# A change to a kernel

A Trainium2 kernel in raw Bass. Each change is traced through the code before it is run; then its result is given, and at the end why.

## The inputs

The reference program's inputs, by name, type and shape:

~~~text
x: float32 [16, 512, 128]
adj: float32 [16, 512, 512]
L0_gnn_weight: float32 [128, 128]
L0_gnn_bias: float32 [128]
L0_ffn_Wr: float32 [128, 8]
L0_ffn_br: float32 [8]
L0_ffn_ln_g: float32 [8, 128]
L0_ffn_ln_b: float32 [8, 128]
L0_ffn_W1: float32 [8, 128, 512]
L0_ffn_b1: float32 [8, 512]
L0_ffn_W2: float32 [8, 512, 128]
L0_ffn_b2: float32 [8, 128]
~~~

## The kernel

This version passes the check below. Parts that the changes do not touch are left out, as marked.

~~~python
import concourse.bass as bass
from concourse import mybir
from contextlib import ExitStack
FP32 = mybir.dt.float32
FP32R = mybir.dt.float32r
BF16 = mybir.dt.bfloat16
I32 = mybir.dt.int32
ALU = mybir.AluOpType
ACT = mybir.ActivationFunctionType
AX = mybir.AxisListType
P = 128
J = 4
TILE = J * P
LN_EPS = 1e-5
BIG = 3.0e38
def build(nc, x, adj, gnn_w, gnn_b, wr, br, ln_g, ln_b, w1, b1, w2, b2, out):
    B, N, D = x.shape
    E = wr.shape[1]
    H = w1.shape[2]
    Q = N // P
    HC = H // P
    K = 2
    TOK = B * N
    UNITS = B // 2
    UT = 2 * Q
    TILES = (TOK * K - E) // TILE + E
    REGION = TOK + TILE
    DUMMY = E * REGION
    RW = D + 2
    BW = HC + 1
    NS = 6
    MAXT = TOK // TILE
    MAGIC = 0x5F3759DF
    ctx = ExitStack()
    with ctx:
        def sb(name, shape, dt=FP32, stack=ctx):
            return stack.enter_context(nc.sbuf_tensor(name, shape, dt))
        def sem(name):
            return ctx.enter_context(nc.semaphore(name))
        sorted_rows = nc.dram_tensor("sorted_rows", [DUMMY + TILE, RW], FP32, kind="Internal").ap()
        ident = sb("ident", [P, P])
        before = sb("before", [P, P], BF16)
        ones = sb("ones", [P, P], BF16)
        ones_row = sb("ones_row", [1, P], FP32R)
        warm = sb("warm", [P, 1])
        prefer_low = sb("prefer_low", [P, E])
        region_of = sb("region_of", [P, E])
        iota_i = sb("iota_i", [P, 64], I32)
        wg_sb = sb("wg_sb", [P, D])
        wr_sb = sb("wr_sb", [P, E])
        br_sb = sb("br_sb", [P, E])
        VR = E * HC + 3 * E
        vecs = sb("vecs", [VR, P])
        vecT = sb("vecT", [P, VR])
        gcol = vecT[:, E * HC:E * HC + E]
        bcol = vecT[:, E * HC + E:E * HC + 2 * E]
        b2col = vecT[:, E * HC + 2 * E:VR]
        pad_tile = sb("pad_tile", [P, J, RW])
        x_all = sb("x_all", [P, B, Q, D])
        w1pack = sb("w1pack", [P, E, 2, H], FP32R)
        w2pack = sb("w2pack", [P, E, 2, HC * D], FP32R)
        bpack = sb("bpack", [P, E, BW])
        tab_e = sb("tab_e", [1, TILES], I32)
        tab_row = sb("tab_row", [1, TILES], I32)
        tab_pad = sb("tab_pad", [1, E], I32)
        tab_land = sb("tab_land", [1, TILES], I32)
        part_a = ExitStack()
        def sa(name, shape, dt=FP32):
            return sb(name, shape, dt, part_a)
        adj_sb = [sa(f"adj_sb{g}", [P, Q, N]) for g in range(2)]
        adjT = [sa(f"adjT{g}", [P, Q, N]) for g in range(2)]
# ... lines 72 to 80 left out
        arg = sa("arg", [P, 3, UT])
        half_bits = sa("half_bits", [P, 3, UT], I32)
        guess = sa("guess", [P, 3, UT])
        newton_a = sa("newton_a", [P, 3, UT])
# ... lines 85 to 87 left out
        shift = [sa(f"shift{u}", [P, 2, UT]) for u in range(2)]
        rows = [sa(f"rows{u}", [P, UT, K, RW]) for u in range(2)]
        slot = [sa(f"slot{u}", [P, K, UT], I32) for u in range(2)]
        lg = sa("lg", [P, UT, E])
        lg2 = sa("lg2", [P, UT, E])
# ... lines 93 to 95 left out
        onehot = sa("onehot", [P, K, UT, E])
        sel = sa("sel", [P, UT, E], BF16)
        place = sa("place", [P, K, UT, E])
        sel_sum = sa("sel_sum", [P, E])
        sel_before = sa("sel_before", [P, E], BF16)
        cnt, nt, one8, t_end, t_start, base_row = (
            sa(n, [1, E]) for n in ("cnt", "nt", "one8", "t_end", "t_start", "base_row"))
        thr = sa("thr", [1, MAXT])
        more = sa("more", [1, E, MAXT])
        tnum, tnum8, eid, real, row_a, row_b = (
            sa(n, [1, TILES]) for n in ("tnum", "tnum8", "eid", "real", "row_a", "row_b"))
        land_i = sa("land_i", [1, 2 * (TILES // 2 + 1)], I32)
        last_land, same, same_real = (sa(n, [1, TILES]) for n in ("last_land", "same", "same_real"))
        ge_end, ge_start, mine, mine_row = (
            sa(n, [1, TILES, E]) for n in ("ge_end", "ge_start", "mine", "mine_row"))
        bias_row = sa("bias_row", [1, Q * D])
        bias_hi = sa("bias_hi", [1, Q * D], FP32R)
        bias_lo = sa("bias_lo", [1, Q * D], FP32R)
        part_a.close()
        w1buf = [sb(f"w1buf{s}", [P, 2, H], FP32R) for s in range(2)]
        w2buf = [sb(f"w2buf{s}", [P, 2, HC * D], FP32R) for s in range(2)]
        bbuf = [sb(f"bbuf{s}", [P, BW]) for s in range(NS)]
        xt = [sb(f"xt{s}", [P, J, RW]) for s in range(NS)]
        x_hi = [sb(f"x_hi{s}", [P, TILE], FP32R) for s in range(2)]
        x_lo = [sb(f"x_lo{s}", [P, TILE], FP32R) for s in range(2)]
        h = sb("h", [P, HC, TILE])
        h_hi = [sb(f"h_hi{s}", [P, HC, TILE], FP32R) for s in range(2)]
        h_lo = [sb(f"h_lo{s}", [P, HC, TILE], FP32R) for s in range(2)]
        yT = sb("yT", [P, TILE])
        ys = [sb(f"ys{s}", [P, J, D]) for s in range(2)]
        result_row = [sb(f"result_row{s}", [P, J], I32) for s in range(2)]
        bank = [ctx.enter_context(nc.psum_tensor(f"bank{i}", [P, 512], FP32)) for i in range(8)]
        psT = [bank[0], bank[1]]
# ... lines 129 to 146 left out
        pool_const = sem("pool_const")
        dve_const = sem("dve_const")
# ... lines 149 to 151 left out
        dummy_written = sem("dummy_written")
# ... lines 153 to 177 left out
        table = sem("table")
        pads_written = sem("pads_written")
        w1_in = [sem(f"w1_in{s}") for s in range(2)]
        w2_in = [sem(f"w2_in{s}") for s in range(2)]
        xt_in = [sem(f"xt_in{s}") for s in range(NS)]
        xt_turned = sem("xt_turned")
        x_split = sem("x_split")
# ... lines 185 to 190 left out
        y_turned = sem("y_turned")
        ys_ready = sem("ys_ready")
        y_scattered = [sem(f"y_scattered{s}") for s in range(2)]
        x1_stored = sem("x1_stored")
        zeros_stored = sem("zeros_stored")
        SMALL = 4 * 16
        VECS = 4 * 16
        NORM = 20
        ROUTE = 23
        TABLE = 23
        POOL_CONST = 9
        DVE_CONST = 13
        def at(u, per, k=0, step=2):
            j, b = u
            return per * b + k if j is None else j * (step * per) + (per * b + k)
        def tat(t, per, k=0):
            return at(t, per, k, NS)
        def by_slot(t, per, slots):
            j, b = t
            r = per * (b // slots + 1)
            return r if j is None else j * (NS // slots * per) + r
        def unit_slot(u, per):
            j, b = u
            r = per * (b // 2 + 1)
            return r if j is None else j * per + r
        def off(u, d):
            return (u[0], u[1] + d)
        def number(u, step, scale=1, add=0):
            j, b = u
            n = scale * b + add
            return n if j is None else j * (step * scale) + n
        def cut(n, size=1):
            return slice(n, n + size) if isinstance(n, int) else bass.ds(n, size)
        def graph(u, g):
            return cut(number(u, 2, 2, g))
        def real_unit(u):
            return u[0] is not None or 0 <= u[1] < UNITS
        def first(u):
            return u[0] is None and u[1] == 0
        def early(eng, value):
            return value if isinstance(value, int) else eng.snap(eng.to_reg(value))
        def walk(eng, body, lo, hi, loop_lo, loop_hi):
            for b in range(lo, loop_lo):
                body((None, b))
            with eng.Fori(0, (loop_hi - loop_lo) // 2) as j:
                body((j, loop_lo))
                body((j, loop_lo + 1))
            for b in range(loop_hi, hi):
                body((None, b))
        HEAD = NS
        TURNS = (TILES - 2 * NS + 1) // NS
        def walk_tiles(eng, body):
            for b in range(HEAD):
                body((None, b))
            with eng.Fori(0, TURNS) as j:
                for b in range(NS):
                    body((j, HEAD + b))
            for b in range(HEAD + NS * TURNS, TILES):
                body((None, b))
        def real_tile(t):
            return t[0] is not None or 0 <= t[1] < TILES
# ... lines 252 to 256 left out
        def _(sp):
            def load_x(u):
                j, b = u
                if j is None:
                    src = x_g[:, 2 * b:2 * b + 2]
                else:
                    src = x_g[:, bass.ds(number(u, 2, 2), 2)]
                sp.dma_start(x_all[:, cut(number(u, 2, 2), 2)], src).then_inc(x_in[b % 2], 16)
            def load_adj(u, g):
                if not first(u):
                    sp.wait_ge(adj_turned, at(off(u, -1), UT, Q * g + Q))
                sp.dma_start(adj_sb[g][:, :, :], adj_g[cut(number(u, 2, 2, g))].rearrange("o p q m -> p (o q) m"))\
                    .then_inc(adj_loaded[g], 16)
            def load_raw(u):
                s = u[1] % 2
                if u[0] is not None or u[1] >= 2:
                    used_b1 = early(sp, at(off(u, -2), 1, 1))
                    sp.wait_ge(w_lo, at(off(u, -2), 2, 2))
                    sp.wait_ge(b1_done, used_b1)
                e = cut(number(u, 2))
                sp.dma_start(w1raw[s][:, :], w1[e].rearrange("o d h -> d (o h)")).then_inc(raw_in[s], 16)
                sp.dma_start(w2raw[s][:, :, :], w2[e].rearrange("o (c p) d -> p (o c) d", p=P)).then_inc(raw_in[s], 16)
            def store_x1(u):
                graphs = cut(number(u, 2, 2), 2)
                sp.dma_start(out_g[:, graphs], x_all[:, graphs]).then_inc(x1_stored, 16)
            load_x((None, 0))
# ... lines 283 to 285 left out
            sp.dma_start(wr_sb[:, :], wr).then_inc(small_loaded, 16)
            sp.dma_start(br_sb[:, :], br.partition_broadcast(P)).then_inc(small_loaded, 16)
            sp.dma_start(vecs[0:E * HC, :], b1.rearrange("e (c p) -> (e c) p", p=P)).then_inc(vecs_loaded, 16)
            for n, v in enumerate((ln_g, ln_b, b2)):
                sp.dma_start(vecs[E * HC + n * E:E * HC + (n + 1) * E, :], v).then_inc(vecs_loaded, 16)
            load_adj((None, 0), 1)
            load_x((None, 1))
            load_raw((None, 0))
            load_raw((None, 1))
            sp.wait_ge(dve_const, 3)
            sp.wait_ge(pool_const, POOL_CONST)
            sp.dma_start(out[TOK:TOK + TILE, :].rearrange("(p j) d -> p j d", j=J), pad_tile[:, :, 0:D]).then_inc(zeros_stored, 16)
            sp.dma_start(sorted_rows[DUMMY:DUMMY + TILE, :].rearrange("(p j) c -> p (j c)", j=J),
                         pad_tile[:, :, :].rearrange("p j c -> p (j c)")).then_inc(dummy_written, 16)
            def unit(u):
                if real_unit(off(u, 1)):
                    load_adj(off(u, 1), 0)
                if u[0] is not None or u[1] + 2 < UNITS:
                    sp.wait_ge(norm, at(u, NORM, 1))
                    load_x(off(u, 2))
                if real_unit(off(u, 1)):
                    load_adj(off(u, 1), 1)
                if not first(u) and real_unit(off(u, 1)):
                    load_raw(off(u, 1))
                if not first(u):
                    sp.wait_ge(x1_ready, at(off(u, -1), 2, 2))
                    store_x1(off(u, -1))
            walk(sp, unit, 0, UNITS, 1, UNITS - 3)
            sp.wait_ge(x1_ready, 2 * UNITS)
            store_x1((None, UNITS - 1))
            sp.wait_ge(table, TABLE)
            for e in range(E):
                row = sp.value_load(tab_pad[0:1, e:e + 1], min_val=0, max_val=DUMMY - TILE)
                sp.dma_start(sorted_rows[bass.ds(row, TILE), :].rearrange("(p j) c -> p (j c)", j=J),
                             pad_tile[:, :, :].rearrange("p j c -> p (j c)")).then_inc(pads_written, 16)
            def expert_of(t):
                return sp.value_load(tab_e[0:1, cut(number(t, NS))], min_val=0, max_val=E - 1)
            def row_of(t):
                return sp.value_load(tab_row[0:1, cut(number(t, NS))], min_val=0, max_val=DUMMY)
            def load_w(t, e, pack, buf, sems):
                s = t[1] % 2
                sp.dma_start(buf[s][:, :, :].rearrange("p a n -> p (a n)").bitcast(FP32),
                             pack[:, cut(e), :, :].rearrange("p o a n -> p (o a n)").bitcast(FP32)).then_inc(sems[s], 16)
            def load_rows(t, e, row):
                s = t[1] % NS
                sp.dma_start(xt[s][:, :, :].rearrange("p j c -> p (j c)"),
                             sorted_rows[bass.ds(row, TILE), :].rearrange("(p j) c -> p (j c)", j=J)).then_inc(xt_in[s], 16)
                sp.dma_start(bbuf[s][:, :], bpack[:, cut(e), :].rearrange("p o b -> p (o b)")).then_inc(xt_in[s], 16)
            sp.wait_ge(w_lo, 2 * UNITS)
            sp.wait_ge(b1_ready, UNITS)
            sp.wait_ge(rows_ready, 9 * UNITS)
            for b in range(2):
                e = expert_of((None, b))
                load_w((None, b), e, w1pack, w1buf, w1_in)
                load_w((None, b), e, w2pack, w2buf, w2_in)
            first_tiles = [(expert_of((None, b)), row_of((None, b))) for b in range(3)]
            for u in range(2):
                sp.wait_ge(scattered[u], UNITS // 2 * UT * K * 16)
            sp.wait_ge(dummy_written, 16)
            sp.wait_ge(pads_written, 16 * E)
            for b in range(3):
                load_rows((None, b), *first_tiles[b])
            e = first_tiles[2][0]
            sp.wait_ge(h_done, HC)
            load_w((None, 2), e, w1pack, w1buf, w1_in)
            def tile(t):
                if real_tile(off(t, 3)):
                    e3rd, row = expert_of(off(t, 3)), row_of(off(t, 3))
                    sp.wait_ge(h_done, tat(t, HC, 2 * HC))
                    load_w(off(t, 3), e3rd, w1pack, w1buf, w1_in)
                    if t[0] is not None or t[1] >= 3:
                        sp.wait_ge(ys_ready, tat(off(t, -3), 2, 2))
                    load_rows(off(t, 3), e3rd, row)
                if real_tile(off(t, 2)):
                    e2nd = expert_of(off(t, 2))
                    used_w2 = early(sp, tat(t, 1, 1))
                    sp.wait_ge(table, TABLE)
                    sp.wait_ge(y_done, used_w2)
                    load_w(off(t, 2), e2nd, w2pack, w2buf, w2_in)
            walk_tiles(sp, tile)
        @block.scalar
        def _(act):
            act.wait_ge(dve_const, 1)
            act.activation(warm[:, :], ones[:, 0:1], ACT.Exp).then_inc(table_in, 1)
            act.wait_ge(table_in, 1)
            act.activation(warm[:, :], ones[:, 0:1], ACT.Identity).then_inc(table_in, 1)
            act.wait_ge(table_in, 2)
            def norm_x(u, g):
                p = u[1] % 2
                ready = early(act, at(u, NORM, NORM))
                act.wait_ge(pool_const, 1)
                act.wait_ge(norm, ready)
                if not first(u):
                    used = early(act, at(off(u, -1), 2, g + 1))
                    act.wait_ge(pool_const, 1)
                    act.wait_ge(g_done, used)
                for q in range(Q):
# ... lines 383 to 385 left out
            def norm_z(u, g):
                p = u[1] % 2
                ready = early(act, at(off(u, 2), NORM, NORM))
                act.wait_ge(pool_const, 1)
                act.wait_ge(norm, ready)
                if not first(u):
                    used = early(act, at(off(u, -1), 2, g + 1))
                    act.wait_ge(pool_const, 1)
                    act.wait_ge(z_turned, used)
                for q in range(Q):
# ... lines 396 to 398 left out
            def copy_adjT(u, g):
                if not first(u):
                    act.wait_ge(g_done, at(off(u, -1), 2, g + 1))
                for r in range(Q):
                    act.wait_ge(adj_turned, at(u, UT, g * Q + r + 1))
                    act.activation(adjT[g][:, r, :], psT[r % 2][:, :], ACT.Copy).then_inc(adjT_ready, 1)
            def copy_gT(u, g):
                if not first(u):
                    act.wait_ge(w_done, at(off(u, -1), 2, g + 1))
                act.wait_ge(g_done, at(u, 2, g + 1))
                act.activation(gT[g][:, :], psG[:, :], ACT.Copy).then_inc(gT_ready, 1)
            def copy_zT(u, g):
                if not first(u):
                    act.wait_ge(l_done, at(off(u, -1), 2, g + 1))
                act.wait_ge(z_turned, at(u, 2, g + 1))
                act.activation(zT[g][:, :], psZ[:, :], ACT.Copy).then_inc(zT_ready, 1)
            def exp_gap(u):
                act.wait_ge(route, at(u, ROUTE, 9))
                act.activation(e2[:, :], gap[:, :], ACT.Exp).then_inc(exp_ready, 1)
# ... lines 418 to 433 left out
            def unit(u):
                if real_unit(u):
                    if not first(u):
                        weights_hi(u)
                    copy_gT(u, 0)
                    copy_adjT(u, 1)
                    if first(u):
                        weights_hi(u)
                if real_unit(off(u, -2)):
                    exp_gap(off(u, -2))
                if real_unit(off(u, -1)):
                    norm_z(off(u, -1), 0)
                    norm_z(off(u, -1), 1)
                if real_unit(u):
                    copy_gT(u, 1)
                if real_unit(off(u, 1)):
                    copy_adjT(off(u, 1), 0)
                if real_unit(off(u, -1)):
                    copy_zT(off(u, -1), 0)
                if real_unit(off(u, 1)):
                    norm_x(off(u, 1), 0)
                if real_unit(off(u, -1)):
                    copy_zT(off(u, -1), 1)
                if real_unit(off(u, 1)):
                    norm_x(off(u, 1), 1)
# ... lines 459 to 476 left out
            def copy_yT(t):
                if t[0] is not None or t[1] >= 1:
                    act.wait_ge(y_turned, tat(t, 1))
                act.wait_ge(y_done, tat(t, 1, 1))
                act.activation(yT[:, :], psY[:, :], ACT.Identity, bias=bbuf[t[1] % NS][:, HC:HC + 1]).then_inc(yT_ready, 1)
            act.activation(warm[:, :], ones[:, 0:1], ACT.Gelu).then_inc(table_in, 1)
            act.wait_ge(table, TABLE)
            gelu((None, 0))
            def tile(t):
                if real_tile(off(t, 1)):
                    gelu(off(t, 1))
                copy_yT(t)
            walk_tiles(act, tile)
        @block.tensor
        def _(pe):
            def turn_adj(u, g, half):
                pe.wait_ge(adj_loaded[g], at(u, 16, 16))
                for r in (2 * half, 2 * half + 1):
                    if not (first(u) and g == 0 and r < 2):
                        pe.wait_ge(adjT_ready, at(u, UT, g * Q + r - 1))
                    for q in range(Q):
                        last = nc.tensor.transpose(psT[r % 2][:, q * P:(q + 1) * P], adj_sb[g][:, q, r * P:(r + 1) * P], ident[:, :])
                    last.then_inc(adj_turned, 1)
            def aggregate(u, g):
                pe.wait_ge(xn_ready, at(u, UT, Q * (g + 1)))
                pe.wait_ge(adjT_ready, at(u, UT, Q * (g + 1)))
                if not (first(u) and g == 0):
                    pe.wait_ge(gT_ready, at(u, 2, g))
                for r in range(Q):
                    last = nc.tensor.matmul(psG[:, :], xn[g][:, r, :], adjT[g][:, r, :], start=(r == 0), stop=(r == Q - 1))
                last.then_inc(g_done, 1)
# ... lines 508 to 520 left out
            def turn_z(u, g):
                pe.wait_ge(z_ready, at(u, UT, Q * (g + 1)))
                if not (first(u) and g == 0):
                    pe.wait_ge(zT_ready, at(u, 2, g))
                for q in range(Q):
                    last = nc.tensor.transpose(psZ[:, q * P:(q + 1) * P], z[g][:, q, :], ident[:, :])
                last.then_inc(z_turned, 1)
            def logits(u, g):
                pe.wait_ge(zT_ready, at(u, 2, g + 1))
                if not first(u) and g == 0:
                    pe.wait_ge(route, at(off(u, -1), ROUTE, 1))
                for q in range(Q):
                    last = nc.tensor.matmul(psL[:, g * Q + q, :], zT[g][:, q * P:(q + 1) * P], wr_sb[:, :], start=True, stop=True)
                last.then_inc(l_done, 1)
# ... lines 535 to 545 left out
            def rank(u):
                pe.wait_ge(route, at(u, ROUTE, 14))
                nc.tensor.matmul(psR[:, :, :], before[:, :], sel[:, :, :], start=True, stop=False)
                nc.tensor.matmul(psR[:, :, :], ones[:, :], sel_before[:, :].unsqueeze(1).to_broadcast([P, UT, E]), start=False, stop=False)
                for t in range(UT - 1):
                    last = nc.tensor.matmul(psR[:, t + 1:UT, :], ones[:, :],
                                            sel[:, t:t + 1, :].to_broadcast([P, UT - 1 - t, E]), start=False, stop=(t == UT - 2))
                last.then_inc(rank_done, 1)
            def unit(u):
                if real_unit(u):
                    aggregate(u, 0)
                    turn_adj(u, 1, 0)
                    shift_bias(u)
                    turn_adj(u, 1, 1)
                if real_unit(off(u, -2)):
                    rank(off(u, -2))
                if real_unit(u):
                    project(u, 0)
                    aggregate(u, 1)
                if real_unit(off(u, 1)):
                    turn_adj(off(u, 1), 0, 0)
                    turn_adj(off(u, 1), 0, 1)
                if real_unit(off(u, -1)):
                    turn_z(off(u, -1), 0)
                if real_unit(u):
                    project(u, 1)
                if real_unit(off(u, -1)):
                    turn_z(off(u, -1), 1)
                    logits(off(u, -1), 0)
                    logits(off(u, -1), 1)
            pe.wait_ge(pool_const, POOL_CONST)
            turn_adj((None, 0), 0, 0)
            turn_adj((None, 0), 0, 1)
            pe.wait_ge(vecs_loaded, VECS)
            nc.tensor.transpose(psVec, vecs[:, :], ident[0:VR, 0:VR]).then_inc(vecs_turned, 1)
            pe.wait_ge(dve_const, DVE_CONST)
            walk(pe, unit, 0, UNITS + 2, 2, UNITS - 2)
            pe.wait_ge(route, ROUTE * UNITS)
            nc.tensor.matmul(psCnt, ones[:, :], sel_before[:, :], start=True, stop=True).then_inc(counted, 1)
            def turn_x(t):
                s = t[1] % NS
                pe.wait_ge(xt_in[s], by_slot(t, 32, NS))
                if t[0] is not None or t[1] >= 1:
                    pe.wait_ge(x_split, tat(t, 2))
                for i in range(J):
                    last = nc.tensor.transpose(psX[:, i * P:(i + 1) * P], xt[s][:, i, 0:D], ident[:, :])
                last.then_inc(xt_turned, 1)
            def up(t):
                p = t[1] % 2
                pe.wait_ge(w1_in[p], by_slot(t, 16, 2))
                pe.wait_ge(x_split, tat(t, 2, 2))
                for c in range(HC):
                    if t[0] is not None or t[1] >= 1:
                        pe.wait_ge(gelu_done, tat(off(t, -1), HC, c + 1))
                    hi, lo = (w1buf[p][:, a, c * P:(c + 1) * P] for a in range(2))
                    nc.tensor.matmul(psH[c][:, :], hi, x_hi[p][:, :], start=True, stop=False)
                    nc.tensor.matmul(psH[c][:, :], hi, x_lo[p][:, :], start=False, stop=False)
                    nc.tensor.matmul(psH[c][:, :], lo, x_hi[p][:, :], start=False, stop=True).then_inc(h_done, 1)
# ... lines 604 to 615 left out
            def turn_y(t):
                pe.wait_ge(yT_ready, tat(t, 1, 1))
                if t[0] is not None or t[1] >= 1:
                    pe.wait_ge(ys_ready, tat(t, 2))
                for i in range(J):
                    last = nc.tensor.transpose(psYt[:, i * P:(i + 1) * P], yT[:, i * P:(i + 1) * P], ident[:, :])
                last.then_inc(y_turned, 1)
            pe.wait_ge(table, 2)
            turn_x((None, 0))
            up((None, 0))
            turn_x((None, 1))
            def tile(t):
                if t[0] is None and t[1] == 1:
                    turn_y((None, 0))
                if real_tile(off(t, 1)):
                    up(off(t, 1))
                if real_tile(off(t, 2)):
                    turn_x(off(t, 2))
                if t[0] is not None or t[1] >= 2:
                    turn_y(off(t, -1))
                down(t)
            walk_tiles(pe, tile)
            turn_y((None, TILES - 1))
        @block.vector
        def _(dve):
            V = nc.vector
            V.memset(ones[:, :], 1.0).then_inc(dve_const, 1)
            V.memset(pad_tile[:, :, :], 0.0).then_inc(dve_const, 1)
            dve.wait_ge(dve_const, 1)
            V.tensor_copy(ones_row[:, :], ones[0:1, :]).then_inc(dve_const, 1)
            V.memset(sel_before[:, :], 0.0).then_inc(dve_const, 1)
            V.memset(one8[:, :], 1.0).then_inc(dve_const, 1)
            V.memset(stats[:, :, :, :], 1.0).then_inc(dve_const, 1)
            dve.wait_ge(pool_const, POOL_CONST)
            V.tensor_scalar(region_of[:, :], iota_i[:, 0:E], float(REGION), None, ALU.mult).then_inc(dve_const, 1)
            V.tensor_scalar(prefer_low[:, :], iota_i[:, 0:E], -1.0, float(E), ALU.mult, ALU.add).then_inc(dve_const, 1)
            V.tensor_scalar(thr[:, :], iota_i[0:1, 0:MAXT], float(TILE), None, ALU.mult).then_inc(dve_const, 1)
            V.tensor_copy(tnum[:, :], iota_i[0:1, 0:TILES]).then_inc(dve_const, 1)
            V.tensor_scalar(tnum8[:, :], iota_i[0:1, 0:TILES], float(TILE), float(-DUMMY), ALU.mult, ALU.add).then_inc(dve_const, 1)
            V.tensor_copy(last_land[:, :], land_i[:, 1:TILES + 1]).then_inc(dve_const, 1)
            V.memset(same[:, :], 0.0).then_inc(dve_const, 1)
            dve.wait_ge(dve_const, DVE_CONST)
            def stats_of_x(n):
                p = n[1] % 2
                dve.wait_ge(x_in[p], unit_slot(n, 16))
                if n[0] is not None or n[1] >= 1:
                    seen = early(dve, at(off(n, -1), NORM, NORM))
                    dve.wait_ge(dve_const, DVE_CONST)
                    dve.wait_ge(norm, seen)
                for t in range(UT):
                    V.bn_stats(stats[:, 1, t, :], x_all[:, graph(n, t // Q), t % Q, :].rearrange("p o d -> p (o d)"))\
                        .then_inc(stats_x, 1)
            def stats_of_x1(u):
                both_in = early(dve, at(u, 2, 2))
                dve.wait_ge(dve_const, DVE_CONST)
                dve.wait_ge(x1_ready, both_in)
                for t in range(UT):
                    V.bn_stats(stats[:, 0, t, :], x_all[:, graph(u, t // Q), t % Q, :].rearrange("p o d -> p (o d)"))\
                        .then_inc(stats_x1, 1)
            def per_tile(ap):
                return ap[:, :].unsqueeze(2).to_broadcast([P, UT, E])
            def per_expert(ap):
                return ap[:, :].unsqueeze(1).to_broadcast([P, UT, E])
            def norms_and_choice(n, norms, choice):
                p = n[1] % 2
# ... lines 681 to 683 left out
                if norms:
                    if real_unit(off(n, -2)):
                        dve.wait_ge(stats_x1, at(off(n, -2), UT, UT))
                    if real_unit(n):
                        dve.wait_ge(stats_x, at(n, UT, UT))
                    V.tensor_tensor(dif[:, :, :], stats[:, :, :, 1], stats[:, :, :, 4], ALU.subtract).then_inc(norm, 1)
                    V.tensor_tensor(spr[:, :, :], stats[:, :, :, 2], stats[:, :, :, 5], ALU.add).then_inc(norm, 1)
                    V.tensor_tensor(tot[:, :, :], stats[:, :, :, 1], stats[:, :, :, 4], ALU.add).then_inc(norm, 1)
# ... lines 692 to 718 left out
                if norms:
                    dve.wait_ge(norm, r(7))
                    V.tensor_scalar(half_bits[:, :, :], arg[:, :, :].bitcast(I32), 1, None, ALU.logical_shift_right).then_inc(norm, 1)
                if choice:
                    dve.wait_ge(route, c(5))
                    V.tensor_tensor(onehot[:, 0, :, :], kk1[:, :, :], per_tile(key1), ALU.is_equal).then_inc(route, 1)
                if norms:
                    dve.wait_ge(norm, r(8))
                    V.tensor_scalar(guess[:, :, :].bitcast(I32), half_bits[:, :, :], -1.0, float(MAGIC), ALU.mult, ALU.add).then_inc(norm, 1)
                if choice:
                    dve.wait_ge(route, c(6))
# ... lines 730 to 739 left out
                if choice:
                    dve.wait_ge(route, c(8))
                    V.tensor_tensor(gap[:, :], top2[:, :], top1[:, :], ALU.subtract).then_inc(route, 1)
                    V.tensor_tensor(eq2[:, :, :], lg2[:, :, :], per_tile(top2), ALU.is_equal).then_inc(route, 1)
                if norms:
# ... lines 745 to 780 left out
            def residual(u, g):
                dve.wait_ge(w_done, at(u, 2, g + 1))
                xs = x_all[:, graph(u, g), :, :].rearrange("p o q d -> p (o q d)")
                V.tensor_tensor(xs, psO[g][:, :], xs, ALU.add).then_inc(x1_ready, 1)
            def make_rows(u):
                p = u[1] % 2
                dve.wait_ge(norm, at(off(u, 2), NORM, NORM - 1))
                dve.wait_ge(rows_free, at(u, 1, 1))
                for t in range(UT):
                    V.tensor_scalar(rows[p][:, t, :, 0:D], x_all[:, graph(u, t // Q), t % Q, :].to_broadcast([P, K, D]),
                                    mean2[p][:, t:t + 1], rstd[p][:, 2, t:t + 1], ALU.subtract, ALU.mult).then_inc(rows_ready, 1)
                idx = rows[p][:, :, :, D:D + 1].bitcast(I32)
                V.tensor_scalar(idx, idx, 4.0 * N, None, ALU.add).then_inc(rows_ready, 1)
# ... lines 794 to 813 left out
            def weights_lo(u):
                s = u[1] % 2
                e = cut(number(u, 2))
                dve.wait_ge(w_hi, at(u, 3, 3))
                V.tensor_tensor(w1pack[:, e, 1, :].rearrange("p o h -> p (o h)"), w1g[:, :],
                                w1pack[:, e, 0, :].rearrange("p o h -> p (o h)").bitcast(FP32), ALU.subtract).then_inc(w_lo, 1)
                V.tensor_tensor(w2pack[:, e, 1, :].rearrange("p o h -> p (o h)"), w2raw[s][:, :, :].rearrange("p c d -> p (c d)"),
                                w2pack[:, e, 0, :].rearrange("p o h -> p (o h)").bitcast(FP32), ALU.subtract).then_inc(w_lo, 1)
            def fold_bias(u):
                dve.wait_ge(b1_done, at(u, 1, 1))
                V.tensor_tensor(bpack[:, cut(number(u, 2)), 0:HC].rearrange("p o c -> p (o c)"), psB1,
                                vecT[:, cut(number(u, 2, HC), HC)], ALU.add).then_inc(b1_ready, 1)
            def unit(u):
                if real_unit(off(u, -1)):
                    residual(off(u, -1), 1)
                    stats_of_x1(off(u, -1))
                norms_and_choice(off(u, 1), u[0] is not None or u[1] <= UNITS, real_unit(off(u, -2)))
                if real_unit(off(u, -2)):
                    make_rows(off(u, -2))
                if real_unit(off(u, -2)):
                    assign(off(u, -2))
                if real_unit(u):
                    residual(u, 0)
                    weights_lo(u)
                    fold_bias(u)
                if u[0] is not None or u[1] + 2 < UNITS:
                    stats_of_x(off(u, 2))
# ... lines 841 to 845 left out
            dve.wait_ge(bias_split, 1)
            V.tensor_tensor(bias_lo[:, :], bias_row[:, :], bias_hi[:, :].bitcast(FP32), ALU.subtract).then_inc(bias_split, 1)
            dve.wait_ge(vecs_turned, 1)
            V.tensor_copy(vecT[:, :], psVec).then_inc(vecT_ready, 1)
# ... lines 850 to 852 left out
            n = [0]
            def step(ins):
                n[0] += 1
                ins.then_inc(table, 1)
                dve.wait_ge(table, n[0])
            te = [1, TILES, E]
            dve.wait_ge(counted, 1)
            step(V.tensor_copy(cnt[:, :], psCnt[0:1, :]))
            step(V.tensor_tensor(base_row[:, :], cnt[:, :], region_of[0:1, :], ALU.add))
            step(V.tensor_copy(tab_pad[:, :], base_row[:, :]))
            step(V.tensor_tensor(more[:, :, :], cnt[:, :].unsqueeze(2).to_broadcast([1, E, MAXT]),
                                 thr[:, :].unsqueeze(1).to_broadcast([1, E, MAXT]), ALU.is_gt))
            step(V.tensor_reduce(nt[:, :], more[:, :, :], AX.X, ALU.add))
            step(V.tensor_tensor_scan(t_end[:, :], one8[:, :], nt[:, :], 0.0, ALU.mult, ALU.add))
            step(V.tensor_tensor(t_start[:, :], t_end[:, :], nt[:, :], ALU.subtract))
            step(V.tensor_tensor(ge_end[:, :, :], tnum[:, :].unsqueeze(2).to_broadcast(te), t_end[:, :].unsqueeze(1).to_broadcast(te), ALU.is_ge))
            step(V.tensor_tensor(ge_start[:, :, :], tnum[:, :].unsqueeze(2).to_broadcast(te), t_start[:, :].unsqueeze(1).to_broadcast(te), ALU.is_ge))
            step(V.tensor_tensor(mine[:, :, :], ge_start[:, :, :], ge_end[:, :, :], ALU.subtract))
            step(V.tensor_reduce(eid[:, :], ge_end[:, :, :], AX.X, ALU.add))
            step(V.tensor_scalar(tab_e[:, :], eid[:, :], float(E - 1), None, ALU.min))
            step(V.tensor_reduce(real[:, :], mine[:, :, :], AX.X, ALU.add))
            step(V.tensor_tensor(same[:, 1:TILES], eid[:, 1:TILES], eid[:, 0:TILES - 1], ALU.is_equal))
            step(V.tensor_tensor(same_real[:, :], same[:, :], real[:, :], ALU.mult))
            step(V.scalar_tensor_tensor(tab_land[:, :], same_real[:, :], float(-J * 16), last_land[:, :], ALU.mult, ALU.add))
            step(V.scalar_tensor_tensor(base_row[:, :], t_start[:, :], float(-TILE), region_of[0:1, :], ALU.mult, ALU.add))
            step(V.tensor_tensor(mine_row[:, :, :], mine[:, :, :], base_row[:, :].unsqueeze(1).to_broadcast(te), ALU.mult))
            step(V.tensor_reduce(row_a[:, :], mine_row[:, :, :], AX.X, ALU.add))
            step(V.tensor_tensor(row_b[:, :], real[:, :], tnum8[:, :], ALU.mult))
            step(V.tensor_tensor(row_a[:, :], row_a[:, :], row_b[:, :], ALU.add))
            step(V.tensor_scalar(row_b[:, :], row_a[:, :], float(DUMMY), None, ALU.add))
            step(V.tensor_copy(tab_row[:, :], row_b[:, :]))
            def split_x(t):
                p = t[1] % 2
                if t[0] is not None or t[1] >= 2:
                    dve.wait_ge(h_done, tat(off(t, -1), HC))
                dve.wait_ge(xt_turned, tat(t, 1, 1))
                V.tensor_copy(x_hi[p][:, :], psX[:, :]).then_inc(x_split, 1)
                dve.wait_ge(x_split, tat(t, 2, 1))
                V.tensor_tensor(x_lo[p][:, :], psX[:, :], x_hi[p][:, :].bitcast(FP32), ALU.subtract).then_inc(x_split, 1)
            def split_h(t, c):
                p = t[1] % 2
                if c == 0 and (t[0] is not None or t[1] >= 2):
                    dve.wait_ge(y_done, tat(off(t, -1), 1))
                if c < 2:
                    dve.wait_ge(hi_done, tat(t, 2, c + 1))
                else:
                    dve.wait_ge(gelu_done, tat(t, HC, c + 1))
                    V.tensor_copy(h_hi[p][:, c, :], h[:, c, :]).then_inc(h_split, 1)
                    dve.wait_ge(h_split, tat(t, 6, (3, 5)[c - 2]))
                V.tensor_tensor(h_lo[p][:, c, :], h[:, c, :], h_hi[p][:, c, :].bitcast(FP32), ALU.subtract).then_inc(h_split, 1)
            def finish(t):
                s, p = t[1] % NS, t[1] % 2
                if t[0] is not None or t[1] >= 2:
                    dve.wait_ge(y_scattered[p], by_slot(off(t, -2), J * 16, 2))
                V.tensor_copy(result_row[p][:, :], xt[s][:, :, D:D + 1].bitcast(I32).rearrange("p j o -> p (j o)"))\
                    .then_inc(ys_ready, 1)
                dve.wait_ge(y_turned, tat(t, 1, 1))
                V.tensor_tensor(ys[p][:, :, :], psYt[:, :].rearrange("p (j d) -> p j d", j=J),
                                xt[s][:, :, D + 1:D + 2].to_broadcast([P, J, D]), ALU.mult).then_inc(ys_ready, 1)
            split_x((None, 0))
            split_h((None, 0), 0)
            split_x((None, 1))
            for c in range(1, HC):
                split_h((None, 0), c)
            def tile(t):
                if real_tile(off(t, 1)):
                    split_h(off(t, 1), 0)
                if real_tile(off(t, 2)):
                    split_x(off(t, 2))
                if real_tile(off(t, 1)):
                    split_h(off(t, 1), 1)
                if t[0] is not None or t[1] >= 1:
                    finish(off(t, -1))
                if real_tile(off(t, 1)):
                    split_h(off(t, 1), 2)
                    split_h(off(t, 1), 3)
            walk_tiles(dve, tile)
            finish((None, TILES - 1))
        @block.gpsimd
        def _(pool):
            G = nc.gpsimd
            G.memset(ident[:, :], 0.0).then_inc(pool_const, 1)
            G.memset(before[:, :], 0.0).then_inc(pool_const, 1)
            pool.wait_ge(pool_const, 2)
            G.affine_select(out=ident[:, :], in_=ident[:, :], compare_op=ALU.not_equal, fill=1.0, base=0,
                            pattern=[[-1, P]], channel_multiplier=1).then_inc(pool_const, 1)
            G.affine_select(out=before[:, :], in_=before[:, :], compare_op=ALU.is_ge, fill=1.0, base=0,
                            pattern=[[-1, P]], channel_multiplier=1).then_inc(pool_const, 1)
            G.iota(iota_i[:, :], pattern=[[1, 64]], base=0, channel_multiplier=0).then_inc(pool_const, 1)
            for u in range(2):
                idx = rows[u][:, :, :, D:D + 1].bitcast(I32).rearrange("p t k o -> p t (k o)")
                G.iota(idx, pattern=[[P, UT], [0, K]], base=2 * N * (u - 2), channel_multiplier=1).then_inc(pool_const, 1)
            G.iota(land_i[:, :], pattern=[[J * 16, TILES // 2 + 1], [0, 2]], base=0, channel_multiplier=0).then_inc(pool_const, 1)
            pool.wait_ge(dve_const, 3)
            G.iota(pad_tile[:, :, D:D + 1].bitcast(I32).rearrange("p j o -> p (j o)"), pattern=[[1, J]], base=TOK,
                   channel_multiplier=J).then_inc(pool_const, 1)
            pool.sem_inc(rows_free, 2)
            def scatter(u):
                p = u[1] % 2
                slots_in = early(pool, at(u, ROUTE, 21))
                pool.wait_ge(pool_const, POOL_CONST)
                pool.wait_ge(route, slots_in)
                for t in range(UT):
                    for k in range(K):
                        G.indirect_dma_start(out=sorted_rows, out_offset=bass.IndirectOffsetOnAxis(ap=slot[p][:, k, t:t + 1], axis=0),
                                             in_=rows[p][:, t, k, :], in_offset=None,
                                             bounds_check=DUMMY - 1, oob_is_err=False).then_inc(scattered[p], 16)
                    if t == 2 and (u[0] is not None or u[1] >= 1):
                        pool.wait_ge(scattered[1 - p], unit_slot(off(u, -1), UT * K * 16))
                        pool.sem_inc(rows_free, 1)
            scatter((None, 0))
            with pool.Fori(0, UNITS // 2 - 1) as j:
                scatter((j, 1))
                scatter((j, 2))
            scatter((None, UNITS - 1))
            def send(t):
                p = t[1] % 2
                both_in = early(pool, tat(t, 2, 2))
                if t[0] is not None or t[1] >= 3:
                    landed = pool.value_load(tab_land[0:1, cut(number(t, NS))], min_val=J * 16, max_val=TILES * J * 16)
                elif t[1] >= 1:
                    landed = by_slot(off(t, -1), J * 16, 2)
                pool.wait_ge(pool_const, POOL_CONST)
                pool.wait_ge(ys_ready, both_in)
                if t[0] is not None or t[1] >= 1:
                    pool.wait_ge(y_scattered[1 - p], landed)
                for i in range(J):
                    G.indirect_dma_start(out=out,
                                         out_offset=bass.IndirectOffsetOnAxis(ap=result_row[p][:, i:i + 1], axis=0),
                                         in_=ys[p][:, i, :], in_offset=None, compute_op=ALU.add).then_inc(y_scattered[p], 16)
            pool.wait_ge(table, TABLE)
            pool.wait_ge(x1_stored, 16 * UNITS)
            pool.wait_ge(zeros_stored, 16)
            walk_tiles(pool, send)
            for s in range(2):
                pool.wait_ge(y_scattered[s], (TILES + 1 - s) // 2 * J * 16)
_INS = ['x', 'adj', 'L0_gnn_weight', 'L0_gnn_bias', 'L0_ffn_Wr', 'L0_ffn_br', 'L0_ffn_ln_g', 'L0_ffn_ln_b',
        'L0_ffn_W1', 'L0_ffn_b1', 'L0_ffn_W2', 'L0_ffn_b2']
def kernel(**inputs):
    import numpy as _np
    import concourse.bacc as _bacc
    from concourse import mybir as _mybir
    from concourse.bass_utils import run_bass_kernel_spmd as _run
    nc = _bacc.Bacc("TRN2", target_bir_lowering=False, num_devices=1)
    arrays, args = {}, []
    for name in _INS:
        a = _np.ascontiguousarray(inputs[name])
        arrays[f"in_{name}_dram"] = a
        args.append(nc.dram_tensor(f"in_{name}_dram", a.shape, _mybir.dt.from_np(a.dtype), kind="ExternalInput").ap())
    B, N, D = inputs["x"].shape
    out = nc.dram_tensor("out_dram", [B * N + TILE, D], _mybir.dt.float32, kind="ExternalOutput").ap()
    build(nc, *args, out)
    r = _run(nc, [arrays], core_ids=[0])
    return r.results[0]["out_dram"][0:B * N].reshape(B, N, D)
~~~

## The check

Each version is built for the chip and then run in the instruction-level simulator with its race detector on. The run must end, and the outputs must be finite and agree with the reference within bounds. A version can fail by a data race, a semaphore race, a deadlock, NaN or inf, wrong values, a read of memory that it has not written, or a refusal by the build. The simulator fills memory that was never written with NaN and refuses most reads of bytes that still belong to an earlier tile. The race detector takes semaphore waits and drains, with what follows from them, as order. Queue order serves between TensorE's matmuls and transposes, except in the row-tile case below; on another engine it does not order a compute instruction's write after an earlier compute instruction's read, whatever the distance. It also counts as data races, when nothing orders them, two engines on one PSUM bank and 32-partition quadrant, reads included; two matmuls from different row tiles of one tiling mode into one bank and quadrant; and two Pool instructions in which different Q7 cores both read or both write the same 16 partitions, the cores being counted from each operand's start partition. A wait on an engine's compute instruction covers its earlier compute instructions. Most reads of SBUF or PSUM bytes last written under another tensor's name are refused, padding included.

## Change 1, to the kernel above

~~~diff
--- before.py
+++ after.py
@@ -37,7 +37,7 @@
             return stack.enter_context(nc.sbuf_tensor(name, shape, dt))
         def sem(name):
             return ctx.enter_context(nc.semaphore(name))
-        sorted_rows = nc.dram_tensor("sorted_rows", [DUMMY + TILE, RW], FP32, kind="Internal").ap()
+        sorted_rows = nc.dram_tensor("sorted_rows", [DUMMY + 2 * TILE, RW], FP32, kind="Internal").ap()
         ident = sb("ident", [P, P])
         before = sb("before", [P, P], BF16)
         ones = sb("ones", [P, P], BF16)
@@ -55,7 +55,7 @@
         gcol = vecT[:, E * HC:E * HC + E]
         bcol = vecT[:, E * HC + E:E * HC + 2 * E]
         b2col = vecT[:, E * HC + 2 * E:VR]
-        pad_tile = sb("pad_tile", [P, J, RW])
+        pad_tile = [sb(f"pad_tile{k}", [P, J, RW]) for k in range(2)]
         x_all = sb("x_all", [P, B, Q, D])
         w1pack = sb("w1pack", [P, E, 2, H], FP32R)
         w2pack = sb("w2pack", [P, E, 2, HC * D], FP32R)
@@ -102,10 +102,11 @@
             sa(n, [1, E]) for n in ("cnt", "nt", "one8", "t_end", "t_start", "base_row"))
         thr = sa("thr", [1, MAXT])
         more = sa("more", [1, E, MAXT])
-        tnum, tnum8, eid, real, row_a, row_b = (
-            sa(n, [1, TILES]) for n in ("tnum", "tnum8", "eid", "real", "row_a", "row_b"))
+        tnum, row_less, eid, real, row_a, row_b = (
+            sa(n, [1, TILES]) for n in ("tnum", "row_less", "eid", "real", "row_a", "row_b"))
         land_i = sa("land_i", [1, 2 * (TILES // 2 + 1)], I32)
-        last_land, same, same_real = (sa(n, [1, TILES]) for n in ("last_land", "same", "same_real"))
+        dummy_i = sa("dummy_i", [1, 2 * (TILES // 2 + 1)], I32)
+        last_land, same, dummy_row = (sa(n, [1, TILES]) for n in ("last_land", "same", "dummy_row"))
         ge_end, ge_start, mine, mine_row = (
             sa(n, [1, TILES, E]) for n in ("ge_end", "ge_start", "mine", "mine_row"))
         bias_row = sa("bias_row", [1, Q * D])
@@ -197,9 +198,9 @@
         VECS = 4 * 16
         NORM = 20
         ROUTE = 23
-        TABLE = 23
-        POOL_CONST = 9
-        DVE_CONST = 13
+        TABLE = 22
+        POOL_CONST = 11
+        DVE_CONST = 15
         def at(u, per, k=0, step=2):
             j, b = u
             return per * b + k if j is None else j * (step * per) + (per * b + k)
@@ -292,11 +293,13 @@
             load_x((None, 1))
             load_raw((None, 0))
             load_raw((None, 1))
-            sp.wait_ge(dve_const, 3)
+            sp.wait_ge(dve_const, 4)
             sp.wait_ge(pool_const, POOL_CONST)
-            sp.dma_start(out[TOK:TOK + TILE, :].rearrange("(p j) d -> p j d", j=J), pad_tile[:, :, 0:D]).then_inc(zeros_stored, 16)
-            sp.dma_start(sorted_rows[DUMMY:DUMMY + TILE, :].rearrange("(p j) c -> p (j c)", j=J),
-                         pad_tile[:, :, :].rearrange("p j c -> p (j c)")).then_inc(dummy_written, 16)
+            for k in range(2):
+                sp.dma_start(out[TOK + k * TILE:TOK + (k + 1) * TILE, :].rearrange("(p j) d -> p j d", j=J), pad_tile[k][:, :, 0:D])\
+                    .then_inc(zeros_stored, 16)
+                sp.dma_start(sorted_rows[DUMMY + k * TILE:DUMMY + (k + 1) * TILE, :].rearrange("(p j) c -> p (j c)", j=J),
+                             pad_tile[k][:, :, :].rearrange("p j c -> p (j c)")).then_inc(dummy_written, 16)
             def unit(u):
                 if real_unit(off(u, 1)):
                     load_adj(off(u, 1), 0)
@@ -317,11 +320,11 @@
             for e in range(E):
                 row = sp.value_load(tab_pad[0:1, e:e + 1], min_val=0, max_val=DUMMY - TILE)
                 sp.dma_start(sorted_rows[bass.ds(row, TILE), :].rearrange("(p j) c -> p (j c)", j=J),
-                             pad_tile[:, :, :].rearrange("p j c -> p (j c)")).then_inc(pads_written, 16)
+                             pad_tile[0][:, :, :].rearrange("p j c -> p (j c)")).then_inc(pads_written, 16)
             def expert_of(t):
                 return sp.value_load(tab_e[0:1, cut(number(t, NS))], min_val=0, max_val=E - 1)
             def row_of(t):
-                return sp.value_load(tab_row[0:1, cut(number(t, NS))], min_val=0, max_val=DUMMY)
+                return sp.value_load(tab_row[0:1, cut(number(t, NS))], min_val=0, max_val=DUMMY + TILE)
             def load_w(t, e, pack, buf, sems):
                 s = t[1] % 2
                 sp.dma_start(buf[s][:, :, :].rearrange("p a n -> p (a n)").bitcast(FP32),
@@ -341,7 +344,7 @@
             first_tiles = [(expert_of((None, b)), row_of((None, b))) for b in range(3)]
             for u in range(2):
                 sp.wait_ge(scattered[u], UNITS // 2 * UT * K * 16)
-            sp.wait_ge(dummy_written, 16)
+            sp.wait_ge(dummy_written, 32)
             sp.wait_ge(pads_written, 16 * E)
             for b in range(3):
                 load_rows((None, b), *first_tiles[b])
@@ -622,8 +625,8 @@
                 last.then_inc(y_turned, 1)
             pe.wait_ge(table, 2)
             turn_x((None, 0))
+            turn_x((None, 1))
             up((None, 0))
-            turn_x((None, 1))
             def tile(t):
                 if t[0] is None and t[1] == 1:
                     turn_y((None, 0))
@@ -640,7 +643,8 @@
         def _(dve):
             V = nc.vector
             V.memset(ones[:, :], 1.0).then_inc(dve_const, 1)
-            V.memset(pad_tile[:, :, :], 0.0).then_inc(dve_const, 1)
+            for k in range(2):
+                V.memset(pad_tile[k][:, :, :], 0.0).then_inc(dve_const, 1)
             dve.wait_ge(dve_const, 1)
             V.tensor_copy(ones_row[:, :], ones[0:1, :]).then_inc(dve_const, 1)
             V.memset(sel_before[:, :], 0.0).then_inc(dve_const, 1)
@@ -651,7 +655,9 @@
             V.tensor_scalar(prefer_low[:, :], iota_i[:, 0:E], -1.0, float(E), ALU.mult, ALU.add).then_inc(dve_const, 1)
             V.tensor_scalar(thr[:, :], iota_i[0:1, 0:MAXT], float(TILE), None, ALU.mult).then_inc(dve_const, 1)
             V.tensor_copy(tnum[:, :], iota_i[0:1, 0:TILES]).then_inc(dve_const, 1)
-            V.tensor_scalar(tnum8[:, :], iota_i[0:1, 0:TILES], float(TILE), float(-DUMMY), ALU.mult, ALU.add).then_inc(dve_const, 1)
+            V.tensor_copy(dummy_row[:, :], dummy_i[:, 0:TILES]).then_inc(dve_const, 1)
+            dve.wait_ge(dve_const, 13)
+            V.scalar_tensor_tensor(row_less[:, :], tnum[:, :], float(TILE), dummy_row[:, :], ALU.mult, ALU.subtract).then_inc(dve_const, 1)
             V.tensor_copy(last_land[:, :], land_i[:, 1:TILES + 1]).then_inc(dve_const, 1)
             V.memset(same[:, :], 0.0).then_inc(dve_const, 1)
             dve.wait_ge(dve_const, DVE_CONST)
@@ -872,14 +878,13 @@
             step(V.tensor_scalar(tab_e[:, :], eid[:, :], float(E - 1), None, ALU.min))
             step(V.tensor_reduce(real[:, :], mine[:, :, :], AX.X, ALU.add))
             step(V.tensor_tensor(same[:, 1:TILES], eid[:, 1:TILES], eid[:, 0:TILES - 1], ALU.is_equal))
-            step(V.tensor_tensor(same_real[:, :], same[:, :], real[:, :], ALU.mult))
-            step(V.scalar_tensor_tensor(tab_land[:, :], same_real[:, :], float(-J * 16), last_land[:, :], ALU.mult, ALU.add))
+            step(V.scalar_tensor_tensor(tab_land[:, :], same[:, :], float(-J * 16), last_land[:, :], ALU.mult, ALU.add))
             step(V.scalar_tensor_tensor(base_row[:, :], t_start[:, :], float(-TILE), region_of[0:1, :], ALU.mult, ALU.add))
             step(V.tensor_tensor(mine_row[:, :, :], mine[:, :, :], base_row[:, :].unsqueeze(1).to_broadcast(te), ALU.mult))
             step(V.tensor_reduce(row_a[:, :], mine_row[:, :, :], AX.X, ALU.add))
-            step(V.tensor_tensor(row_b[:, :], real[:, :], tnum8[:, :], ALU.mult))
+            step(V.tensor_tensor(row_b[:, :], real[:, :], row_less[:, :], ALU.mult))
             step(V.tensor_tensor(row_a[:, :], row_a[:, :], row_b[:, :], ALU.add))
-            step(V.tensor_scalar(row_b[:, :], row_a[:, :], float(DUMMY), None, ALU.add))
+            step(V.tensor_tensor(row_b[:, :], row_a[:, :], dummy_row[:, :], ALU.add))
             step(V.tensor_copy(tab_row[:, :], row_b[:, :]))
             def split_x(t):
                 p = t[1] % 2
@@ -910,9 +915,8 @@
                 V.tensor_tensor(ys[p][:, :, :], psYt[:, :].rearrange("p (j d) -> p j d", j=J),
                                 xt[s][:, :, D + 1:D + 2].to_broadcast([P, J, D]), ALU.mult).then_inc(ys_ready, 1)
             split_x((None, 0))
-            split_h((None, 0), 0)
             split_x((None, 1))
-            for c in range(1, HC):
+            for c in range(HC):
                 split_h((None, 0), c)
             def tile(t):
                 if real_tile(off(t, 1)):
@@ -943,9 +947,11 @@
                 idx = rows[u][:, :, :, D:D + 1].bitcast(I32).rearrange("p t k o -> p t (k o)")
                 G.iota(idx, pattern=[[P, UT], [0, K]], base=2 * N * (u - 2), channel_multiplier=1).then_inc(pool_const, 1)
             G.iota(land_i[:, :], pattern=[[J * 16, TILES // 2 + 1], [0, 2]], base=0, channel_multiplier=0).then_inc(pool_const, 1)
-            pool.wait_ge(dve_const, 3)
-            G.iota(pad_tile[:, :, D:D + 1].bitcast(I32).rearrange("p j o -> p (j o)"), pattern=[[1, J]], base=TOK,
-                   channel_multiplier=J).then_inc(pool_const, 1)
+            G.iota(dummy_i[:, :], pattern=[[0, TILES // 2 + 1], [TILE, 2]], base=DUMMY, channel_multiplier=0).then_inc(pool_const, 1)
+            pool.wait_ge(dve_const, 4)
+            for k in range(2):
+                G.iota(pad_tile[k][:, :, D:D + 1].bitcast(I32).rearrange("p j o -> p (j o)"), pattern=[[1, J]],
+                       base=TOK + k * TILE, channel_multiplier=J).then_inc(pool_const, 1)
             pool.sem_inc(rows_free, 2)
             def scatter(u):
                 p = u[1] % 2
@@ -982,7 +988,7 @@
                                          in_=ys[p][:, i, :], in_offset=None, compute_op=ALU.add).then_inc(y_scattered[p], 16)
             pool.wait_ge(table, TABLE)
             pool.wait_ge(x1_stored, 16 * UNITS)
-            pool.wait_ge(zeros_stored, 16)
+            pool.wait_ge(zeros_stored, 32)
             walk_tiles(pool, send)
             for s in range(2):
                 pool.wait_ge(y_scattered[s], (TILES + 1 - s) // 2 * J * 16)
@@ -1000,7 +1006,7 @@
         arrays[f"in_{name}_dram"] = a
         args.append(nc.dram_tensor(f"in_{name}_dram", a.shape, _mybir.dt.from_np(a.dtype), kind="ExternalInput").ap())
     B, N, D = inputs["x"].shape
-    out = nc.dram_tensor("out_dram", [B * N + TILE, D], _mybir.dt.float32, kind="ExternalOutput").ap()
+    out = nc.dram_tensor("out_dram", [B * N + 2 * TILE, D], _mybir.dt.float32, kind="ExternalOutput").ap()
     build(nc, *args, out)
     r = _run(nc, [arrays], core_ids=[0])
     return r.results[0]["out_dram"][0:B * N].reshape(B, N, D)
~~~

### Trace

1. The hunks in diff order.
 - `sorted_rows` in DRAM grows from `DUMMY + TILE` to `DUMMY + 2 * TILE` rows.
 - `pad_tile` becomes a list of two [P, J, RW] SBUF tensors.
 - In part A, `tnum8` becomes `row_less`, `same_real` becomes `dummy_row`, and `dummy_i` [1, 2*(TILES//2+1)] I32 is new.
 - Constants: TABLE 23→22, POOL_CONST 9→11, DVE_CONST 13→15.
 - SP: the first wait on `dve_const` goes 3→4. Two zero stores and two dummy stores replace one of each. The pads come from `pad_tile[0]`. The bound in `row_of` grows by TILE, and `dummy_written` is awaited at 32.
 - PE: `turn_x((None, 1))` moves ahead of `up((None, 0))`.
 - DVE constants: two pad memsets, a copy into `dummy_row`, a wait `dve_const` ≥ 13, then `row_less`.
 - DVE table: `same_real` is dropped, `tab_land` uses `same`, and the row arithmetic uses `dummy_row` and `row_less`.
 - DVE prologue: `split_x((None, 1))` comes before `split_h((None, 0), 0)`.
 - Pool: iota of `dummy_i`, two pad iotas after `dve_const` ≥ 4, and `zeros_stored` awaited at 32.
 - `out` gets 2*TILE extra rows.

2. DRAM bounds. Dummy tiles start at DUMMY or DUMMY+512 and read 512 rows, so the last row read is DUMMY+1023. The tensor ends at DUMMY + 2*512. `max_val=DUMMY + TILE` permits both starts. The pad indices are TOK to TOK+511 and TOK+512 to TOK+1023, inside the new `out`. These bounds close.

3. Pool counts. The increments of `pool_const` are: two memsets (2), two affine_selects (4), `iota_i` (5), two `rows` iotas (7), `land_i` (8), `dummy_i` (9), two pad iotas (11). POOL_CONST=11 agrees. The pad iotas wait `dve_const` ≥ 4, which must cover both memsets. On DVE the order is ones 1, `pad_tile[0]` 2, `pad_tile[1]` 3, `ones_row` 4, so 4 covers both pad memsets. DVE has not yet reached its `pool_const` wait at that point, so no cycle arises there.

4. DVE constant counts. Is the inserted `dve.wait_ge(dve_const, 13)` reachable? DVE's increments in program order are:
 - ones: 1
 - `pad_tile[0]`, `pad_tile[1]`: 2, 3
 - `ones_row`: 4
 - `sel_before`: 5
 - `one8`: 6
 - `stats`: 7
 - (wait `pool_const` ≥ 11)
 - `region_of`: 8
 - `prefer_low`: 9
 - `thr`: 10
 - `tnum`: 11
 - `dummy_row`: 12
 
 Next comes the wait for 13. The thirteenth increment belongs to `V.scalar_tensor_tensor(row_less...)`, which stands behind that wait on the same engine.

5. Could another increment supply the missing one? The same count of the old code gives ones 1, pad 2, `ones_row` 3, `sel_before` 4, `one8` 5, `stats` 6, `region_of` 7, `prefer_low` 8, `thr` 9, `tnum` 10, `tnum8` 11, `last_land` 12, `same` 13. That is exactly the old DVE_CONST=13, with every increment printed and all on DVE. The new total is 12 + `row_less` 13 + `last_land` 14 + `same` 15 = 15, which agrees with the new DVE_CONST. So the final constant is right, and only the intermediate wait is one too high. The dependency it should cover, `dummy_row`, completes at 12. No printed line of another engine raises `dve_const`. The question therefore follows through to a failure: DVE stops at that wait for ever.

6. What stands behind it. DVE never reaches `stats_of_x`, so `norm` stays 0. ACT waits in `norm_x` on `norm`. PE, after its first transposes, waits `pe.wait_ge(dve_const, DVE_CONST)`, that is 15, with 12 present. SP waits `norm` in `unit`, and Pool waits `route` in `scatter`. None of them can raise `dve_const`, so the stop is general. The Trainium skill's page on debugging hangs names an unsatisfiable semaphore wait as a usual cause of a hang.

7. Remaining places, as if that wait were passed. `tab_land`: `last_land[t]` = ((t+1)//2)*64. For t=3 it is 128, or 64 when `same` is 1, still at `min_val` 64. For two successive dummy tiles `eid` is E for both, so `same`=1 and the send does not wait for tile t-1. Do they collide in `out`? The rows read alternate with t%2, so the indices lie in different 512-row blocks. Tile t-2, in the same block, is covered by `finish`, which waits `y_scattered[p]` at `by_slot(off(t, -2), J * 16, 2)`. The first dummy tile has `eid` E against E-1 or less before it, so `same`=0 and it waits for the last real tile, whose pads hit block 0. This closes.

8. Row arithmetic. For a real tile, `row_a` = region - t_start*512, plus 512t - dummy_row, plus dummy_row, giving region + 512(t - t_start). For a dummy tile, 0 + dummy_row. The steps now number 22, agreeing with TABLE. `dummy_i` is written by the Pool iota and read after `pool_const` ≥ 11. Its value is DUMMY + 512*(i%2).

9. The PE reorder. `turn_x((None, 1))` waits `xt_in[1]` ≥ 32 and `x_split` ≥ 2. SP issues `load_rows` for tiles 0 to 2 before its `h_done` wait, and DVE's `split_x((None, 0))` gives 2. DVE's `split_x((None, 1))` waits `xt_turned` ≥ 2, now issued before `up((None, 0))`. No cycle there. Is psX in a psH bank? The names' definitions are left out; however, the old order let `turn_x(1)` write psX after `up(0)` with no wait on ACT's reading of psH, which a shared bank would have made a collision in the passing version. `x_hi[1]` and `x_lo[1]` are first written here, so no earlier reader of these two tensors is lost.

10. Weighing. The two-block dummy scheme, the counts for `table`, `pool_const` and `zeros_stored`, and the reorder all hold on the printed lines. The one fault is the wait for 13 where only 12 increments precede it, with the thirteenth behind it on the same engine. It is certain on every schedule and is met before any main work. The forecast is a deadlock.

Verdict before the run: it deadlocks (chance of passing: 2 in 100).

### Result

The version deadlocked.

~~~text
DeadlockException: Deadlock detected!
simulate(): machine quiescent with 12 timeline(s) still parked — deadlock:
  Core 0: DVE waits for an instruction of its own.
  The program has branches, so an instruction said to be still to come may never run.
  Core 0: DVE is stuck at I-5025 (TensorScalarPtr, kernel.py:660): dve_const (Sem110) is 12 and must be >= 13. DVE I-5025 (TensorScalarPtr, kernel.py:660) would add 1, but DVE is stuck at it; 2 more instructions would add to it.
  Core 0: PL is stuck at I-6997 (RegisterMove, just before kernel.py:963): route (Sem132) is 0 and must be >= 21. DVE I-5304 (TensorTensor, kernel.py:700) would add 1, but comes 149 instructions after I-5025, where DVE is stuck; 137 more instructions would add to it.
  Core 0: ACT is stuck at I-1662 (Activation, kernel.py:387): norm (Sem117) is 0 and must be >= 20. DVE I-5039 (TensorTensor, kernel
~~~

## Trying a fix

Steps 4 and 5 found this fault. The message confirms it: DVE is stuck at line 660, the `row_less` instruction, with `dve_const` at 12 and 13 awaited, and that same instruction would add the thirteenth. The wait has to ask for 12, the count that `dummy_row` completes.

~~~diff
--- before.py
+++ after.py
@@ -657,5 +657,5 @@
             V.tensor_copy(tnum[:, :], iota_i[0:1, 0:TILES]).then_inc(dve_const, 1)
             V.tensor_copy(dummy_row[:, :], dummy_i[:, 0:TILES]).then_inc(dve_const, 1)
-            dve.wait_ge(dve_const, 13)
+            dve.wait_ge(dve_const, 12)
             V.scalar_tensor_tensor(row_less[:, :], tnum[:, :], float(TILE), dummy_row[:, :], ALU.mult, ALU.subtract).then_inc(dve_const, 1)
             V.tensor_copy(last_land[:, :], land_i[:, 1:TILES + 1]).then_inc(dve_const, 1)
~~~

Twelve increments stand before the wait, and the twelfth is the copy into `dummy_row`, so the wait is met and still covers both operands of `row_less`. Later increments stay at 13, 14 and 15, and no total or space changes. The risk is a second fault behind the stop: the shortened `tab_land` wait on tile sends, or the reordered `turn_x`. The counts of all three semaphores close on paper, which favours a pass. Chance of passing: 77 in 100.

The patched version passed the check.

The run confirms that a wait at 12 lets the program end with values within bounds and no race reported; the patched version was not run on a chip. The patch cures the fault. It adds no order beyond what `row_less` needs, and gives up no part of the change and no overlap that the change intended. The dummy blocks, the shorter `tab_land` wait and the PE reorder passed together, and none was tested alone. The printed lines show no other place to mend.

## Why change 1 failed

The rule comes from the code and the message: an engine cannot pass a wait on an increment that only its own later instruction gives. Before the change no such wait was needed, since `tnum8` was computed from `iota_i` and immediates, and `iota_i` was covered by the wait on `pool_const`. The new `row_less` reads two fresh DVE results, so the wait cannot simply go: the Trainium skill's Vector engine page says DVE's own drain does not make a same-engine read-after-write safe. A chip would hang too (not run).

The trace in hindsight. The forecast was right. Steps 4 and 5 decided it, and they hold. Step 6's account of ACT and Pool agrees with the message. The left-out lines of `norm_x` and the psX and psH definitions played no part in the verdict. Steps 7 to 9 cleared the dummy blocks, the table count of 22 and the PE reorder; the patched version keeps all of these and passed, so the check raises no objection to them together.

To carry over. When a change inserts a wait between two instructions of one engine, on a counting semaphore that this engine alone raises, count the engine's increments before that point. The threshold must be at least the producer's position and below that of the consumer which waits.
